# A change to a kernel

A Trainium2 kernel in Tile. Each change is traced through the code before it is run; then its result is given, and at the end why.

## The inputs

From the reference program:

~~~python
kernel_name = 'mk_conv_seq_d2_conv_nchw192_8c7def'
~~~

The reference program's inputs, by name, type and shape:

~~~text
x: float32 [16, 192, 56, 56]
L0_conv_norm1_g: float32 [192]
L0_conv_norm1_b: float32 [192]
L0_conv_qkv_w: float32 [192, 576]
L0_conv_qkv_b: float32 [576]
L0_conv_proj_w: float32 [192, 192]
L0_conv_proj_b: float32 [192]
L0_conv_rel_bias: float32 [169, 6]
L0_conv_norm2_g: float32 [192]
L0_conv_norm2_b: float32 [192]
L0_conv_fc1_w: float32 [192, 768]
L0_conv_fc1_b: float32 [768]
L0_conv_fc2_w: float32 [768, 192]
L0_conv_fc2_b: float32 [192]
L1_conv_w1: float32 [48, 192]
L1_conv_gamma: float32 [48]
L1_conv_beta: float32 [48]
L1_conv_running_mean: float32 [48]
L1_conv_running_var: float32 [48]
L1_conv_w2: float32 [1728, 48]
L1_conv_b2: float32 [1728]
L1_conv_bias: float32 [192]
~~~

## The kernel

This version passes the check below.

~~~python
from contextlib import ExitStack
import concourse.bass as bass
import concourse.tile as tile
from concourse import mybir
from concourse.masks import make_identity
from concourse._compat import with_exitstack
F32 = mybir.dt.float32
AF = mybir.ActivationFunctionType
ALU = mybir.AluOpType
AX = mybir.AxisListType
DIM, HEADS, HD = 192, 6, 32
C0, C1 = 128, 64
IMG = 56
NTOK = IMG * IMG
WS, SHIFT = 7, 3
NWIN = IMG // WS
N = WS * WS
T = WS * IMG
PW = 64 + N
HALF = IMG // 2
STEPS = NWIN // 2
HID = 4 * DIM
NFC = HID // 128
RED = DIM // 4
NTAP = 4
SCALE = HD ** -0.5
EPS = 1e-5
MASKED = -3.0e38
LAST = IMG - SHIFT
PR = 14
@with_exitstack
def tile_swin_then_dynamic_conv(
    ctx: ExitStack,
    tc: tile.TileContext,
    x,
    norm1_g,
    norm1_b,
    qkv_w,
    qkv_b,
    proj_w,
    proj_b,
    rel_bias,
    norm2_g,
    norm2_b,
    fc1_w,
    fc1_b,
    fc2_w,
    fc2_b,
    w1,
    gamma,
    beta,
    running_mean,
    running_var,
    w2,
    b2,
    conv_bias,
    win_mask,
    out,
):
    nc = tc.nc
    B = x.shape[0]
    NS = B * STEPS
    ctx.enter_context(nc.allow_non_contiguous_dma(reason="parameters, once"))
    const = ctx.enter_context(tc.tile_pool(name="const", bufs=1))
    xpool = ctx.enter_context(tc.tile_pool(name="xpool", bufs=3))
    work = ctx.enter_context(tc.tile_pool(name="work", bufs=2))
    one = ctx.enter_context(tc.tile_pool(name="one", bufs=1))
    small = ctx.enter_context(tc.tile_pool(name="small", bufs=4))
    psum = ctx.enter_context(tc.tile_pool(name="psum", bufs=1, space=bass.MemoryType.PSUM))
    def bank(name, k):
        return psum.tile([128, 512], F32, tag=f"bank{k}", name=name)
    def banks(name, k):
        return psum.tile([128, 2, 512], F32, tag=f"banks{k}", name=name)
    def mm(dst, lhs, rhs, start, stop):
        nc.tensor.matmul(dst, lhs, rhs, start=start, stop=stop, skip_group_check=True)
    def load_x(b):
        t0 = xpool.tile([128, IMG + 1, IMG], F32, tag="x0", name=f"x0_{b}")
        t1 = xpool.tile([128, HALF + 1, IMG], F32, tag="x1", name=f"x1_{b}")
        nc.sync.dma_start(t0[:, 1 : 1 + LAST], x[b, 0:C0, SHIFT:IMG])
        nc.sync.dma_start(t0[:, 1 + LAST : 1 + IMG], x[b, 0:C0, 0:SHIFT])
        nc.sync.dma_start(t1[0:64, 1 : 1 + HALF], x[b, C0:DIM, SHIFT : SHIFT + HALF])
        nc.sync.dma_start(t1[64:128, 1 : 1 + LAST - HALF], x[b, C0:DIM, SHIFT + HALF : IMG])
        nc.sync.dma_start(t1[64:128, 1 + LAST - HALF : 1 + HALF], x[b, C0:DIM, 0:SHIFT])
        return t0, t1
    images = {0: load_x(0)}
    ident = const.tile([128, 128], F32, tag="ident", name="ident")
    make_identity(nc, ident)
    eps_t = const.tile([128, 1], F32, tag="eps", name="eps_t")
    nc.vector.memset(eps_t, EPS)
    sel = const.tile([128, 3, 32], F32, tag="sel", name="sel")
    nc.vector.memset(sel, 0.0)
    nc.vector.memset(sel[:, 0], 1.0 / DIM)
    nc.vector.memset(sel[0:64, 1], 1.0 / DIM)
    nc.vector.memset(sel[64:128, 2], 1.0 / DIM)
    spread = const.tile([128, 128], F32, tag="spread", name="spread")
    nc.vector.memset(spread, 0.0)
    for p in range(0, 128, 32):
        nc.vector.memset(spread[p : p + 1], 1.0)
    ones = one.tile([128, 128], F32, tag="e", name="ones", bufs=4)
    nc.vector.memset(ones, 1.0 / DIM)
    def column(src, lo, name, n=128):
        t = const.tile([n, 1], F32, tag=name, name=name)
        nc.scalar.dma_start(t, src[lo : lo + n].rearrange("(p o) -> p o", o=1))
        return t
    def column2(src, name):
        t = const.tile([128, 1], F32, tag=name, name=name)
        for h in range(2):
            nc.scalar.dma_start(
                t[h * 64 : h * 64 + 64], src[C0:DIM].rearrange("(p o) -> p o", o=1)
            )
        return t
    def rows2(dst, src):
        for h in range(2):
            nc.scalar.dma_start(dst[h * 64 : h * 64 + 64], src[C0:DIM])
    g10, g11 = column(norm1_g, 0, "g10"), column2(norm1_g, "g11")
    be10, be11 = column(norm1_b, 0, "be10"), column2(norm1_b, "be11")
    g20, g21 = column(norm2_g, 0, "g20"), column2(norm2_g, "g21")
    be20, be21 = column(norm2_b, 0, "be20"), column2(norm2_b, "be21")
    f2b0, f2b1 = column(fc2_b, 0, "f2b0"), column2(fc2_b, "f2b1")
    pb0, pb1 = column(proj_b, 0, "pb0"), column2(proj_b, "pb1")
    cb0, cb1 = column(conv_bias, 0, "cb0"), column2(conv_bias, "cb1")
    def fold(raw0, raw1, g0, g1, dst0, dst1, n, name):
        nc.vector.tensor_scalar(dst0, raw0, g0, None, ALU.mult)
        nc.vector.tensor_scalar(dst1, raw1, g1, None, ALU.mult)
        half = n // 2
        pm = banks(f"{name}_m", 0)
        for c in range(2):
            cs = slice(c * half, (c + 1) * half)
            mm(pm[:, c, :half], ones, dst0[:, cs], True, False)
            mm(pm[:, c, :half], ones[0:64], dst1[0:64, cs], False, True)
        for d in (dst0, dst1):
            dv = d.rearrange("p (c n) -> p c n", c=2)
            nc.vector.tensor_tensor(dv, dv, pm[:, :, :half], ALU.subtract)
    def shift(dst, raw0, raw1, lo, n, be0, be1):
        mm(dst, raw0[:, lo : lo + n], be0, True, False)
        mm(dst, raw1[0:64, lo : lo + n], be1[0:64], False, True)
    raw = one.tile([128, 2, 3 * DIM], F32, tag="hid", name="raw")
    nc.scalar.dma_start(raw[:, 0], qkv_w[0:C0])
    rows2(raw[:, 1], qkv_w)
    eff = one.tile([128, 2, 3 * DIM], F32, tag="kbd", name="eff")
    fold(raw[:, 0], raw[:, 1], g10, g11, eff[:, 0], eff[:, 1], 3 * DIM, "fq")
    wqkv = const.tile([128, 2, 3 * DIM], F32, tag="wqkv", name="wqkv")
    for to, lo, n, s in (
        (0, 0, 128, SCALE),
        (128, DIM, 128, 1.0),
        (256, 128, 64, SCALE),
        (320, DIM + 128, 64, 1.0),
        (384, 2 * DIM, DIM, 1.0),
    ):
        nc.vector.tensor_scalar(
            wqkv[:, :, to : to + n], eff[:, :, lo : lo + n], s, None, ALU.mult
        )
    qkb = const.tile([128, 3], F32, tag="qkb", name="qkb")
    for dst, at, lo, n in ((0, 0, 0, 128), (1, 0, DIM, 128), (2, 0, 128, 64), (2, 64, DIM + 128, 64)):
        nc.scalar.dma_start(
            qkb[at : at + n, dst : dst + 1], qkv_b[lo : lo + n].rearrange("(p o) -> p o", o=1)
        )
    pq = bank("qkb_p", 0)
    shift(pq[:, 0:1], raw[:, 0], raw[:, 1], 0, 128, be10, be11)
    shift(pq[:, 1:2], raw[:, 0], raw[:, 1], DIM, 128, be10, be11)
    shift(pq[0:64, 2:3], raw[:, 0], raw[:, 1], 128, 64, be10, be11)
    shift(pq[64:128, 2:3], raw[:, 0], raw[:, 1], DIM + 128, 64, be10, be11)
    nc.vector.tensor_tensor(qkb, qkb, pq[:, 0:3], ALU.add)
    nc.vector.tensor_scalar(qkb[:, 0:1], qkb[:, 0:1], SCALE, None, ALU.mult)
    nc.vector.tensor_scalar(qkb[0:64, 2:3], qkb[0:64, 2:3], SCALE, None, ALU.mult)
    wp0 = const.tile([128, DIM], F32, tag="wp0", name="wp0")
    nc.scalar.dma_start(wp0, proj_w[0:C0])
    wp1 = const.tile([128, C0], F32, tag="wp1", name="wp1")
    rows2(wp1, proj_w[:, 0:C0])
    wp2 = const.tile([128, 128], F32, tag="wp2", name="wp2")
    nc.vector.memset(wp2, 0.0)
    for h in range(2):
        nc.scalar.dma_start(
            wp2[h * 64 : h * 64 + 64, h * 64 : h * 64 + 64], proj_w[C0:DIM, C0:DIM]
        )
    bv0, bv1 = column(qkv_b, 2 * DIM, "bv0"), column(qkv_b, 2 * DIM + 128, "bv1", 64)
    pv = bank("bv_p", 1)
    shift(pv[:, 0:1], raw[:, 0], raw[:, 1], 2 * DIM, 128, be10, be11)
    shift(pv[0:64, 1:2], raw[:, 0], raw[:, 1], 2 * DIM + 128, 64, be10, be11)
    nc.vector.tensor_tensor(bv0, bv0, pv[:, 0:1], ALU.add)
    nc.vector.tensor_tensor(bv1, bv1, pv[0:64, 1:2], ALU.add)
    pv = bank("pb_p", 0)
    mm(pv[:, 0:1], wp0[:, 0:C0], bv0, True, False)
    mm(pv[:, 0:1], wp1[0:64], bv1, False, True)
    for h in range(2):
        p = slice(h * 64, h * 64 + 64)
        mm(pv[p, 1:2], wp0[:, C0:DIM], bv0, True, False)
        mm(pv[p, 1:2], wp2[0:64, 0:64], bv1, False, True)
    nc.vector.tensor_tensor(pb0, pb0, pv[:, 0:1], ALU.add)
    nc.vector.tensor_tensor(pb1, pb1, pv[:, 1:2], ALU.add)
    rawf = one.tile([128, 2, HID], F32, tag="hid", name="rawf")
    nc.scalar.dma_start(rawf[:, 0], fc1_w[0:C0])
    rows2(rawf[:, 1], fc1_w)
    wf1 = const.tile([128, 2, HID], F32, tag="wf1", name="wf1")
    fold(rawf[:, 0], rawf[:, 1], g20, g21, wf1[:, 0], wf1[:, 1], HID, "ff")
    f1b = const.tile([128, NFC], F32, tag="f1b", name="f1b")
    nc.scalar.dma_start(f1b, fc1_b.rearrange("(f p) -> p f", p=128))
    pf = bank("f1b_p", 1)
    for f in range(NFC):
        shift(pf[:, f : f + 1], rawf[:, 0], rawf[:, 1], f * 128, 128, be20, be21)
    nc.vector.tensor_tensor(f1b, f1b, pf[:, :NFC], ALU.add)
    wf2 = const.tile([128, NFC, DIM], F32, tag="wf2", name="wf2")
    nc.scalar.dma_start(wf2, fc2_w.rearrange("(f p) n -> p f n", p=128))
    rel_r = work.tile([PW, N, HEADS], F32, tag="y", name="rel_r")
    nc.vector.memset(rel_r, 0.0)
    mask_t = one.tile([PW, 2, 2, N], F32, tag="prt", name="mask_t", bufs=4)
    nc.scalar.dma_start(mask_t, win_mask)
    side = 2 * WS - 1
    for j in range(2):
        for yq in range(WS):
            q = j * 64 + yq * WS
            nc.sync.dma_start(
                rel_r[q : q + WS].rearrange("p (y x) h -> p y (x h)", y=WS),
                bass.AP(
                    rel_bias.tensor,
                    yq * side * HEADS,
                    [[HEADS, WS], [side * HEADS, WS], [1, WS * HEADS]],
                ),
            )
    bias_t = const.tile([PW, 2, 2, HEADS, N], F32, tag="bias_t", name="bias_t")
    rel_hk = rel_r[:, ::-1, :].rearrange("p k h -> p h k")
    for r in range(2):
        for e in range(2):
            cut = mask_t[:, r, e, :].rearrange("p (o k) -> p o k", o=1)
            nc.vector.tensor_tensor(
                bias_t[:, r, e], rel_hk, cut.broadcast_to([PW, HEADS, N]), ALU.add
            )
    w1n = one.tile([RED, 3, 64], F32, tag="prt", name="w1n", bufs=4)
    nc.scalar.dma_start(w1n, w1.rearrange("r (k c) -> r k c", c=64))
    w1d = one.tile([RED, 2, 64], F32, tag="prt", name="w1d", bufs=4)
    for h in range(2):
        nc.vector.tensor_copy(w1d[:, h], w1n[:, 2])
    w1t = const.tile([128, 2, RED], F32, tag="w1t", name="w1t")
    pt = bank("w1p", 0)
    nc.tensor.transpose(
        pt[:, 0:RED], w1n[:, 0:2].rearrange("r k c -> r (k c)"), ident[:RED, :RED]
    )
    nc.tensor.transpose(pt[:, 64 : 64 + RED], w1d.rearrange("r k c -> r (k c)"), ident[:RED, :RED])
    nc.vector.tensor_copy(
        w1t, pt[:, 0:128].rearrange("p (k r) -> p k r", k=2)[:, :, 0:RED]
    )
    w2n = one.tile([128, 2, NTAP, RED], F32, tag="prt", name="w2n", bufs=4)
    w2v = w2.rearrange("(c t) r -> c t r", t=9)[:, 0:NTAP, :]
    b2t = const.tile([128, 2, NTAP], F32, tag="b2t", name="b2t")
    b2v = b2.rearrange("(c t) -> c t", t=9)[:, 0:NTAP]
    nc.scalar.dma_start(w2n[:, 0], w2v[0:C0])
    nc.scalar.dma_start(b2t[:, 0], b2v[0:C0])
    rows2(w2n[:, 1], w2v)
    rows2(b2t[:, 1], b2v)
    w2t = const.tile([RED, 2, NTAP, 128], F32, tag="w2t", name="w2t")
    for kc in range(2):
        pt = bank(f"w2p_{kc}", kc)
        for t in range(NTAP):
            nc.tensor.transpose(pt[:RED, t * 128 : (t + 1) * 128], w2n[:, kc, t, :], ident)
        nc.vector.tensor_copy(w2t[:, kc].rearrange("p t c -> p (t c)"), pt[:RED, :])
    ga, bt = column(gamma, 0, "ga", RED), column(beta, 0, "bt", RED)
    rm, rv = column(running_mean, 0, "rm", RED), column(running_var, 0, "rv", RED)
    bn_s = const.tile([RED, 1], F32, tag="bn_s", name="bn_s")
    bn_b = const.tile([RED, 1], F32, tag="bn_b", name="bn_b")
    nc.scalar.activation(bn_s, rv, AF.Sqrt, bias=eps_t[:RED])
    nc.vector.reciprocal(bn_s, bn_s)
    nc.vector.tensor_tensor(bn_s, bn_s, ga, ALU.mult)
    nc.vector.tensor_tensor(bn_b, rm, bn_s, ALU.mult)
    nc.vector.tensor_tensor(bn_b, bt, bn_b, ALU.subtract)
    nc.vector.tensor_scalar(bn_s, bn_s, 1.0 / NTOK, None, ALU.mult)
    kbd = one.tile([128, 3, NWIN, 4, N], F32, tag="kbd", name="kbd")
    vbd = const.tile([128, 2, NWIN, HEADS // 2, 64], F32, tag="vbd", name="vbd")
    prob = [
        const.tile([128, 2 * HEADS, 64], F32, tag=f"prob{i}", name=f"prob{i}") for i in range(4)
    ]
    win0 = const.tile([128, 2, NWIN, 64], F32, tag="win0", name="win0")
    win1 = const.tile([128, NWIN, 64], F32, tag="win1", name="win1")
    for t in [kbd, vbd, win0, win1] + prob:
        nc.gpsimd.memset(t, 0.0)
    def rows_of(i):
        x0, x1 = images[i // STEPS]
        s = (i % STEPS) * WS
        return (
            x0[:, 1:, :].rearrange("p (h r) c -> p h r c", h=2)[:, :, s : s + WS, :],
            x1[:, 1 + s : 1 + s + WS, :],
        )
    def flat_of(i):
        v0, v1 = rows_of(i)
        return v0.rearrange("p h r c -> p h (r c)"), v1.rearrange("p r c -> p (r c)")
    sqs, stats = {}, {}
    def norm_squares(key, i, side, engine):
        v0, v1 = flat_of(i)
        s0 = one.tile([128, 2, T], F32, tag=f"sq0{side}", name=f"sq0_{key}")
        s1 = one.tile([128, T], F32, tag=f"sq1{side}", name=f"sq1_{key}")
        if engine is nc.scalar:
            nc.scalar.activation(s0, v0, AF.Square)
            nc.scalar.activation(s1, v1, AF.Square)
        else:
            engine.tensor_tensor(s0, v0, v0, ALU.mult)
            engine.tensor_tensor(s1, v1, v1, ALU.mult)
        sqs[key] = s0, s1
    def norm_stats(key, i, side):
        v0, v1 = flat_of(i)
        s0, s1 = sqs.pop(key)
        st = bank(f"st_{key}", side)
        for k in range(2):
            for h in range(2):
                for at, u0, u1 in ((side * 64, v0, v1), ((1 - side) * 64, s0, s1)):
                    lhs, rhs = (sel[:, 0], u0[:, h]) if k == 0 else (sel[:, 1 + h], u1)
                    p = at + h * 32
                    mm(st[p : p + 32, :T], lhs, rhs, k == 0, k == 1)
        stats[side] = st
    def norm_devs(keys):
        sides = sorted(keys)
        d = one.tile([128, T], F32, tag="dev", name=f"dev_{keys[sides[0]]}")
        mean = {s: slice(s * 64, s * 64 + 64) for s in sides}
        var = {s: slice(64 - s * 64, 128 - s * 64) for s in sides}
        for s in sides:
            nc.scalar.activation(d[var[s]], stats[s][mean[s], :T], AF.Square)
        for s in sides:
            nc.vector.tensor_tensor(d[var[s]], stats[s][var[s], :T], d[var[s]], ALU.subtract)
        p = slice(0, 128) if len(sides) == 2 else var[sides[0]]
        nc.scalar.activation(d[p], d[p], AF.Sqrt, bias=eps_t[p])
        nc.vector.reciprocal(d[p], d[p])
        stats.clear()
        return d
    def norm_spread(keys, d):
        out = {}
        if 0 in keys:
            bs = [bank(f"bc{h}_{keys[0]}", h) for h in range(2)]
            for h in range(2):
                p = slice(64 + h * 32, 96 + h * 32)
                mm(bs[h][:, :T], spread[p], d[p], True, True)
            out[0] = one.tile([128, 2, T], F32, tag="sq00", name=f"dv_{keys[0]}")
        if 1 in keys:
            b2 = banks(f"bc_{keys[1]}", 0)
            for h in range(2):
                p = slice(h * 32, h * 32 + 32)
                mm(b2[:, h, :T], spread[p], d[p], True, True)
            out[1] = one.tile([128, 2, T], F32, tag="sq01", name=f"dv_{keys[1]}")
        if 0 in keys:
            for h in range(2):
                nc.vector.tensor_copy(out[0][:, h], bs[h][:, :T])
        if 1 in keys:
            nc.scalar.copy(out[1], b2[:, :, :T])
        return out
    def norm1_scale(i, dv):
        v0, v1 = rows_of(i)
        b4 = dv.rearrange("p h (r c) -> p h r c", c=IMG)
        w0 = win0[:, :, :, 0:N].rearrange("p h w (r c) -> p h r w c", c=WS)
        w1_ = win1[:, :, 0:N].rearrange("p w (r c) -> p r w c", c=WS)
        cut = WS - SHIFT
        for ws, cs, at, n in (
            (slice(0, NWIN - 1), slice(0, WS), SHIFT, NWIN - 1),
            (slice(NWIN - 1, NWIN), slice(0, cut), IMG - cut, 1),
            (slice(NWIN - 1, NWIN), slice(cut, WS), 0, 1),
        ):
            m = n * (cs.stop - cs.start)
            def wide(v):
                return v[..., at : at + m]
            for h in range(2):
                nc.gpsimd.tensor_tensor(
                    w0[:, h, :, ws, cs],
                    wide(v0[:, h]).rearrange("p r (w c) -> p r w c", w=n),
                    wide(b4[:, h]).rearrange("p r (w c) -> p r w c", w=n),
                    ALU.mult,
                )
            for h in range(2):
                p = slice(h * 64, h * 64 + 64)
                nc.gpsimd.tensor_tensor(
                    w1_[p, :, ws, cs],
                    wide(v1[p]).rearrange("p r (w c) -> p r w c", w=n),
                    wide(b4[p, h]).rearrange("p r (w c) -> p r w c", w=n),
                    ALU.mult,
                )
    def norm2_scale(i, dv):
        v0, v1 = flat_of(i)
        y0 = one.tile([128, 2, T], F32, tag="yn0", name=f"yn0_{i}")
        y1 = one.tile([128, T], F32, tag="yn1", name=f"yn1_{i}")
        nc.gpsimd.tensor_tensor(y0, v0, dv, ALU.mult)
        for h in range(2):
            p = slice(h * 64, h * 64 + 64)
            nc.gpsimd.tensor_tensor(y1[p], v1[p], dv[p, h], ALU.mult)
        return y0, y1
    def long(dst, w, cols, r0, start):
        for h in range(2):
            mm(dst[h], w[:, 0, cols], r0[h], start, not start)
    def short(dst, w, cols, r1, start):
        for h in range(2):
            p = slice(h * 64, h * 64 + 64)
            mm(dst[h], w[p, 1, cols], r1[p], start, not start)
    def attention_qk(i):
        r0 = [win0[:, h, :, 0:N] for h in range(2)]
        r1 = win1[:, :, 0:N]
        q4 = one.tile([128, 2, T], F32, tag="q4", name=f"q4_{i}")
        q2 = one.tile([128, T], F32, tag="q2", name=f"q2_{i}")
        ps, dsts = [], []
        for name, k in (("q", 1), ("k", 2), ("e", 0)):
            p = banks(f"p{name}_{i}", k)
            ps.append(p)
            dsts.append([p[:, h, :T].rearrange("p (w t) -> p w t", t=N) for h in range(2)])
        for m in range(3):
            long(dsts[m], wqkv, slice(m * 128, (m + 1) * 128), r0, True)
        for m in range(3):
            short(dsts[m], wqkv, slice(m * 128, (m + 1) * 128), r1, False)
        pq, pk, pe = ps
        nc.scalar.activation(q4, pq[:, :, :T], AF.Identity, bias=qkb[:, 0:1])
        for h in range(4):
            p = slice(h * HD, (h + 1) * HD)
            nc.vector.tensor_scalar(
                kbd[p, 0:2, :, h, :],
                pk[p, :, :T].rearrange("p h (w t) -> p h w t", t=N),
                qkb[p, 1:2],
                None,
                ALU.add,
            )
        for a in range(2):
            nc.scalar.activation(
                q2[a * 64 : a * 64 + 64], pe[0:64, a, :T], AF.Identity, bias=qkb[0:64, 2:3]
            )
            for h in range(2):
                p = slice(64 + h * HD, 64 + (h + 1) * HD)
                g = a * 2 + h
                nc.scalar.activation(
                    kbd[g * HD : (g + 1) * HD, 2, :, g, :],
                    pe[p, a, :T].rearrange("p (w t) -> p w t", t=N),
                    AF.Identity,
                    bias=qkb[p, 2:3],
                )
        return q4, q2
    def attention_v(i):
        pvs = [banks(f"pv_{i}_{blk}", k) for blk, k in ((0, 2), (1, 0))]
        def at(blk, e, h):
            return pvs[blk][:, h, e * 256 : e * 256 + DIM]
        def whole(blk, start):
            for e in range(2):
                ws = slice(4 * blk + 2 * e, 4 * blk + 2 * e + 2)
                for h in range(2):
                    lhs = win0[:, h, ws, :].rearrange("p w t -> p (w t)")
                    mm(at(blk, e, h), lhs, wqkv[:, 0, 2 * DIM :], start and e == 0, not start)
        def rest(blk, start):
            for e in range(2):
                ws = slice(4 * blk + 2 * e, 4 * blk + 2 * e + 2)
                for h in range(2):
                    p = slice(h * 64, h * 64 + 64)
                    lhs = win1[p, ws, :].rearrange("p w t -> p (w t)")
                    mm(at(blk, e, h), lhs, wqkv[p, 1, 2 * DIM :], start and e == 0, not start)
        whole(0, True)
        rest(0, False)
        rest(1, True)
        whole(1, False)
        return pvs
    def attention_v_out(pvs):
        for blk, pv in enumerate(pvs):
            src = pv.rearrange("p h (w n) -> p h w n", w=2)[:, :, :, 0:DIM]
            src = src.rearrange("p h w (g j d) -> p h w g j d", j=2, d=HD)
            for s in range(2):
                for j in range(2):
                    for h in range(2):
                        dst = vbd[j * 64 : j * 64 + N, h].rearrange(
                            "p (b w s) g (j d) -> p b w s g j d", b=2, s=2, j=2
                        )[:, blk, :, s, :, j, :]
                        f = src[s * 64 : s * 64 + N, h, :, :, j, :]
                        if j == 0:
                            nc.vector.tensor_copy(dst, f)
                        else:
                            nc.scalar.copy(dst, f)
    def attention_scores(i, q4, q2):
        last = i % STEPS == STEPS - 1
        es, ehs = [], []
        def add(wp):
            sc = banks(f"sc_{i}_{wp}", (1, 2, 0, 1)[wp])
            for g in range(4):
                a, heads = g % 2, slice(0, 4 * N) if g < 2 else slice(4 * N, 6 * N)
                for s in range(2):
                    w = wp * 2 + s
                    m = 64 - s * (64 - N)
                    cols = slice(w * N, w * N + m)
                    if g < 2:
                        lhs, rhs = q4[:, a, cols], kbd[:, a, w]
                    else:
                        lhs, rhs = q2[:, cols], kbd[:, 2, w, 2 * a : 2 * a + 2]
                    mm(
                        sc[s * 64 : s * 64 + m, a, heads],
                        lhs,
                        rhs.rearrange("p h t -> p (h t)"),
                        True,
                        True,
                    )
            e = one.tile([PW, 2, HEADS * N], F32, tag="e", name=f"e_{i}_{wp}", bufs=4)
            rel = bias_t[:, :, int(wp == 3)].rearrange("p r h k -> p r (h k)")
            if not last:
                rel = rel[:, 0:1, :].broadcast_to([PW, 2, HEADS * N])
            nc.vector.tensor_tensor(e, sc[:PW, :, : HEADS * N], rel, ALU.add)
            es.append(e)
            ehs.append(e.rearrange("p a (h k) -> p (a h) k", k=N))
        def top(wp):
            t = small.tile([PW, 2 * HEADS, 1], F32, tag="top", name=f"top_{i}_{wp}")
            nc.vector.tensor_reduce(t, ehs[wp], AX.X, ALU.max)
            nc.vector.tensor_tensor(
                ehs[wp], ehs[wp], t.broadcast_to([PW, 2 * HEADS, N]), ALU.subtract
            )
            nc.scalar.activation(es[wp], es[wp], AF.Exp)
        def share(wp):
            t = small.tile([PW, 2 * HEADS, 1], F32, tag="tot", name=f"tot_{i}_{wp}")
            nc.vector.tensor_reduce(t, ehs[wp], AX.X, ALU.add)
            nc.vector.reciprocal(t, t)
            nc.gpsimd.tensor_tensor(
                prob[wp][:PW, :, 0:N], ehs[wp], t.broadcast_to([PW, 2 * HEADS, N]), ALU.mult
            )
        add(0)
        add(1)
        top(0)
        add(2)
        top(1)
        add(3)
        top(2)
        share(0)
        top(3)
        for wp in range(1, 4):
            share(wp)
    def attention_turn(i, wp):
        pt = banks(f"pt_{i}_{wp}", wp % 2)
        for a in range(2):
            for g in range(3):
                h = a * HEADS + 2 * g
                nc.tensor.transpose(
                    pt[:, a, g * PW : (g + 1) * PW],
                    prob[wp][:PW, h : h + 2, :].rearrange("p h k -> p (h k)"),
                    ident[:PW, :PW],
                )
        prt = one.tile([128, 2, 3 * PW], F32, tag="prt", name=f"prt_{i}_{wp}", bufs=4)
        nc.scalar.copy(prt, pt[:, :, : 3 * PW])
        return prt
    def attention_weigh(po, po1, wp, prt):
        for s in range(2):
            w = wp * 2 + s
            for a, g in ((0, 0), (0, 1), (1, 0), (1, 1), (0, 2), (1, 2)):
                o = po[:, a] if g < 2 else po1
                at = (g if g < 2 else a) * 64
                mm(
                    o[at : at + 64, w * N : (w + 1) * N],
                    vbd[:, a, w, g, :],
                    prt[:, a, g * PW + s * 64 : g * PW + s * 64 + N],
                    True,
                    True,
                )
    def attention_values(i, prts):
        po, po1 = banks(f"po_{i}", 0), bank(f"po1_{i}", 1)
        for wp in range(4):
            attention_weigh(po, po1, wp, prts[wp])
        o = one.tile([128, 3, WS, NWIN, WS], F32, tag="o", name=f"o_{i}")
        for k, src in enumerate((po[:, 0], po[:, 1], po1)):
            nc.scalar.copy(
                o[:, k].rearrange("p r w c -> p w r c"),
                src[:, :T].rearrange("p (w r c) -> p w r c", r=WS, c=WS),
            )
        return o.rearrange("p k r w c -> p k (r w c)")
    def project(i, o):
        pp1, pp = bank(f"pp1_{i}", 0), banks(f"pp_{i}", 1)
        for a in range(2):
            p = slice(a * 64, a * 64 + 64)
            mm(pp[:, a, :T], wp1[p], o[p, 2], True, False)
        for a in range(2):
            mm(pp1[a * 64 : a * 64 + 64, :T], wp0[:, C0:DIM], o[:, a], True, False)
        mm(pp1[:, :T], wp2, o[:, 2], False, True)
        for a in range(2):
            mm(pp[:, a, :T], wp0[:, 0:C0], o[:, a], False, True)
        v0, v1 = rows_of(i)
        q1 = pp1[:, :T].rearrange("p (r c) -> p r c", c=IMG)
        q0 = pp[:, :, :T].rearrange("p h (r c) -> p h r c", c=IMG)
        rolls = ((0, IMG - SHIFT, SHIFT), (IMG - SHIFT, IMG, 0))
        for lo, hi, to in rolls:
            xs = v1[:, :, to : to + hi - lo]
            nc.vector.scalar_tensor_tensor(xs, q1[:, :, lo:hi], pb1, xs, ALU.add, ALU.add)
        for a in range(2):
            for lo, hi, to in rolls:
                xs = v0[:, a, :, to : to + hi - lo]
                nc.vector.scalar_tensor_tensor(xs, q0[:, a, :, lo:hi], pb0, xs, ALU.add, ALU.add)
    def mlp_first(i, yn, hid, between):
        y0, y1 = [yn[0][:, h] for h in range(2)], yn[1]
        phs, dsts = {}, {}
        def cols(f):
            return slice(f * 128, (f + 1) * 128)
        def take(f):
            phs[f] = banks(f"ph_{i}_{f}", (1, 2, 0)[f % 3])
            dsts[f] = [phs[f][:, h, :T] for h in range(2)]
        def gelu(f):
            nc.scalar.activation(hid[:, f], phs[f][:, :, :T], AF.Gelu, bias=f1b[:, f : f + 1])
        for f in range(3):
            take(f)
            long(dsts[f], wf1, cols(f), y0, True)
        for f in range(3):
            short(dsts[f], wf1, cols(f), y1, False)
            gelu(f)
        for f in range(3, NFC):
            take(f)
            short(dsts[f], wf1, cols(f), y1, True)
        between()
        for f in range(3, NFC):
            long(dsts[f], wf1, cols(f), y0, False)
            gelu(f)
    def mlp_second(i, hid, turn):
        pf1, pf = bank(f"pf1_{i}", 0), banks(f"pf_{i}", 2)
        for f in range(NFC):
            for a in range(2):
                mm(
                    pf1[a * 64 : a * 64 + 64, :T],
                    wf2[:, f, C0:DIM],
                    hid[:, f, a],
                    f == 0,
                    f == NFC - 1,
                )
        for f in range(NFC):
            for a in range(2):
                mm(pf[:, a, :T], wf2[:, f, 0:C0], hid[:, f, a], f == 0, f == NFC - 1)
            if f >= 2:
                turn(f - 2)
        return pf1, pf
    sums = {}
    def mlp_out(i, pf1, pf):
        b, s = divmod(i, STEPS)
        if s == 0:
            sums[b] = small.tile([128, 2, STEPS], F32, tag="sums", name=f"sums_{b}")
        v0, v1 = flat_of(i)
        nc.vector.scalar_tensor_tensor(
            v1, pf1[:, :T], f2b1, v1, ALU.add, ALU.add, accum_out=sums[b][:, 1, s : s + 1]
        )
        nc.vector.scalar_tensor_tensor(
            v0, pf[:, :, :T], f2b0, v0, ALU.add, ALU.add, accum_out=sums[b][:, 0, s : s + 1]
        )
    def taps_pool(b):
        pooled = small.tile([128, 2, 1], F32, tag="pooled", name=f"pooled_{b}")
        nc.vector.tensor_reduce(pooled, sums.pop(b), AX.X, ALU.add)
        x0, x1 = images[b]
        nc.gpsimd.tensor_copy(x0[:, 0, :], x0[:, IMG, :])
        nc.vector.tensor_copy(x1[0:64, 0, :], x1[64:128, HALF, :])
        nc.vector.tensor_copy(x1[64:128, 0, :], x1[0:64, HALF, :])
        return pooled
    def taps_first(b, pooled):
        pt = bank(f"t_{b}", 1)
        for kc in range(2):
            mm(pt[:RED, 0:1], w1t[:, kc, :], pooled[:, kc, :], kc == 0, kc == 1)
        tt = small.tile([RED, 1], F32, tag="tt", name=f"tt_{b}")
        nc.scalar.activation(tt, pt[:RED, 0:1], AF.Relu, bias=bn_b, scale=bn_s)
        return tt
    def taps_second(b, tt):
        pw = bank(f"w_{b}", 1)
        for kc in range(2):
            for t in range(NTAP):
                c = kc * NTAP + t
                mm(pw[:, c : c + 1], w2t[:, kc, t, :], tt, True, True)
        wt = small.tile([128, 2, NTAP], F32, tag="wt", name=f"wt_{b}")
        nc.vector.tensor_tensor(
            wt, pw[:, : 2 * NTAP].rearrange("p (k t) -> p k t", t=NTAP), b2t, ALU.add
        )
        return wt
    def conv_begin(b, wt, n):
        kc, lo = (0, n * PR) if n < 4 else (1, (n - 4) * PR)
        y = work.tile([128, PR, IMG], F32, tag="y", name=f"y_{b}_{n}")
        nc.scalar.activation(
            y,
            images[b][kc][:, lo : lo + PR],
            AF.Identity,
            bias=(cb0, cb1)[kc],
            scale=wt[:, kc, 1:2],
        )
        return y
    def conv_rest(b, wt, n, y):
        kc, lo = (0, n * PR) if n < 4 else (1, (n - 4) * PR)
        xk, cb = images[b][kc], (cb0, cb1)[kc]
        up, cur = xk[:, lo : lo + PR], xk[:, lo + 1 : lo + 1 + PR]
        def tap(t, dst, src):
            nc.vector.scalar_tensor_tensor(
                dst, src, wt[:, kc, t : t + 1], dst, ALU.mult, ALU.add
            )
        tap(0, y[:, :, 1:], up[:, :, : IMG - 1])
        tap(2, y[:, :, : IMG - 1], up[:, :, 1:])
        if n in (3, 5):
            p = slice(0, 128) if kc == 0 else slice(64, 128)
            nc.vector.tensor_copy(
                y[p, LAST - 3 * PR, :], cb[p].broadcast_to([p.stop - p.start, IMG])
            )
        tap(3, y[:, :, 1:], cur[:, :, : IMG - 1])
        halves = [(slice(0, 128), slice(0, C0), lo)]
        if kc:
            halves = [(slice(h * 64, h * 64 + 64), slice(C0, DIM), lo + h * HALF) for h in range(2)]
        for p, c, at in halves:
            k = min(PR, LAST - at)
            nc.sync.dma_start(out[b, c, at + SHIFT : at + SHIFT + k], y[p, 0:k])
            if k < PR:
                nc.sync.dma_start(out[b, c, 0 : PR - k], y[p, k:PR])
    yns, convs, qs = {}, [], {}
    ctx.enter_context(tc.manual_schedule())
    def has(i):
        return 0 <= i < NS
    norm_squares("1_0", 0, 0, nc.gpsimd)
    for i in range(-1, NS + 2):
        if (i + 2) % STEPS == 0 and 0 < (i + 2) // STEPS < B:
            b = (i + 2) // STEPS
            images[b] = load_x(b)
        keys = {}
        if has(i + 1):
            keys[0] = f"1_{i + 1}"
            norm_stats(keys[0], i + 1, 0)
        if has(i - 1):
            keys[1] = f"2_{i - 1}"
            norm_stats(keys[1], i - 1, 1)
        dev = norm_devs(keys) if keys else None
        taps = convs[-1] if convs and "pooled" in convs[-1] else None
        def first_tap():
            if taps:
                taps["tt"] = taps_first(taps["b"], taps.pop("pooled"))
        hid = None
        if has(i - 2):
            hid = one.tile([128, NFC, 2, T], F32, tag="hid", name=f"hid_{i - 2}")
            mlp_first(i - 2, yns.pop(i - 2), hid, first_tap)
        else:
            first_tap()
        dvs = norm_spread(keys, dev) if keys else {}
        if 0 in keys:
            norm1_scale(i + 1, dvs[0])
        if has(i):
            attention_scores(i, *qs.pop(i))
        ys = []
        if convs and "wt" in convs[0]:
            c = convs[0]
            ys = [(c, c["n"] + k, conv_begin(c["b"], c["wt"], c["n"] + k)) for k in range(2)]
        prts = []
        def turn(wp):
            if has(i):
                prts.append(attention_turn(i, wp))
        if hid is not None:
            mlp_out(i - 2, *mlp_second(i - 2, hid, turn))
        else:
            for wp in range(4):
                turn(wp)
        if has(i + 2):
            norm_squares(f"1_{i + 2}", i + 2, 0, nc.gpsimd)
        if 1 in keys:
            yns[i - 1] = norm2_scale(i - 1, dvs[1])
        o = attention_values(i, prts) if has(i) else None
        for c, n, y in ys:
            conv_rest(c["b"], c["wt"], n, y)
            c["n"] = n + 1
            if n == 5:
                convs.pop(0)
        if has(i + 1):
            qs[i + 1] = attention_qk(i + 1)
        if taps:
            taps["wt"] = taps_second(taps["b"], taps.pop("tt"))
        if o is not None:
            project(i, o)
            norm_squares(f"2_{i}", i, 1, nc.scalar)
        if has(i + 1):
            attention_v_out(attention_v(i + 1))
        if has(i - 2) and (i - 2) % STEPS == STEPS - 1:
            b = (i - 2) // STEPS
            convs.append({"b": b, "n": 0, "pooled": taps_pool(b)})
    c = convs.pop()
    wt = taps_second(c["b"], taps_first(c["b"], c["pooled"]))
    for n in range(6):
        conv_rest(c["b"], wt, n, conv_begin(c["b"], wt, n))
_INS = [
    "x",
    "L0_conv_norm1_g",
    "L0_conv_norm1_b",
    "L0_conv_qkv_w",
    "L0_conv_qkv_b",
    "L0_conv_proj_w",
    "L0_conv_proj_b",
    "L0_conv_rel_bias",
    "L0_conv_norm2_g",
    "L0_conv_norm2_b",
    "L0_conv_fc1_w",
    "L0_conv_fc1_b",
    "L0_conv_fc2_w",
    "L0_conv_fc2_b",
    "L1_conv_w1",
    "L1_conv_gamma",
    "L1_conv_beta",
    "L1_conv_running_mean",
    "L1_conv_running_var",
    "L1_conv_w2",
    "L1_conv_b2",
    "L1_conv_bias",
]
_OUTS = [((16, DIM, IMG, IMG), "float32")]
def _window_masks():
    import numpy as np
    late = np.arange(WS) >= WS - SHIFT
    ys, xs = np.repeat(late, WS), np.tile(late, WS)
    m = np.zeros((PW, 2, 2, N), np.float32)
    for s in range(2):
        for row in range(2):
            for pair in range(2):
                cut = np.zeros((N, N), bool)
                if row:
                    cut |= ys[:, None] != ys[None, :]
                if pair and s:
                    cut |= xs[:, None] != xs[None, :]
                m[s * 64 : s * 64 + N, row, pair] = np.where(cut, np.float32(MASKED), 0)
    return m
def kernel(**inputs):
    import numpy as _np
    import concourse.bacc as _bacc
    import concourse.tile as _tile
    from concourse import mybir as _mybir
    from concourse.bass_utils import run_bass_kernel_spmd as _run
    nc = _bacc.Bacc("TRN2", target_bir_lowering=False, num_devices=1)
    arrays, args = {}, []
    for name, value in [(n, inputs[n]) for n in _INS] + [("win_mask", _window_masks())]:
        a = _np.ascontiguousarray(value)
        arrays[f"in_{name}_dram"] = a
        args.append(
            nc.dram_tensor(
                f"in_{name}_dram", a.shape, _mybir.dt.from_np(a.dtype), kind="ExternalInput"
            ).ap()
        )
    for i, (shape, dtype) in enumerate(_OUTS):
        dt = _mybir.dt.from_np(_np.dtype(dtype))
        args.append(nc.dram_tensor(f"out_{i}_dram", shape, dt, kind="ExternalOutput").ap())
    with _tile.TileContext(nc) as tc:
        tile_swin_then_dynamic_conv(tc, *args)
    r = _run(nc, [arrays], core_ids=[0])
    return r.results[0]["out_0_dram"]
~~~

## The check

Each version is built for the chip and then run in the instruction-level simulator with its race detector on. The run must end, and the outputs must be finite and agree with the reference within bounds. A version can fail by a data race, a semaphore race, a deadlock, NaN or inf, wrong values, a read of memory that it has not written, or a refusal by the build. The simulator fills memory that was never written with NaN and refuses most reads of bytes that still belong to an earlier tile. Tile gives a tile its slot at its first write; tiles of one tag take their slots in the order in which the code first writes them, while other ready work may be reordered; a deadlock over slots is found when the kernel is built.

## Change 1, to the kernel above

~~~diff
--- before.py
+++ after.py
@@ -263,7 +263,7 @@
     nc.vector.tensor_tensor(bn_b, rm, bn_s, ALU.mult)
     nc.vector.tensor_tensor(bn_b, bt, bn_b, ALU.subtract)
     nc.vector.tensor_scalar(bn_s, bn_s, 1.0 / NTOK, None, ALU.mult)
-    kbd = one.tile([128, 3, NWIN, 4, N], F32, tag="kbd", name="kbd")
+    kbd = one.tile([128, 3, NWIN, 2, N], F32, tag="kbd", name="kbd")
     vbd = const.tile([128, 2, NWIN, HEADS // 2, 64], F32, tag="vbd", name="vbd")
     prob = [
         const.tile([128, 2 * HEADS, 64], F32, tag=f"prob{i}", name=f"prob{i}") for i in range(4)
@@ -403,7 +403,7 @@
         for h in range(4):
             p = slice(h * HD, (h + 1) * HD)
             nc.vector.tensor_scalar(
-                kbd[p, 0:2, :, h, :],
+                kbd[p, 0:2, :, h % 2, :],
                 pk[p, :, :T].rearrange("p h (w t) -> p h w t", t=N),
                 qkb[p, 1:2],
                 None,
@@ -417,7 +417,7 @@
                 p = slice(64 + h * HD, 64 + (h + 1) * HD)
                 g = a * 2 + h
                 nc.scalar.activation(
-                    kbd[g * HD : (g + 1) * HD, 2, :, g, :],
+                    kbd[g * HD : (g + 1) * HD, 2, :, h, :],
                     pe[p, a, :T].rearrange("p (w t) -> p w t", t=N),
                     AF.Identity,
                     bias=qkb[p, 2:3],
@@ -465,23 +465,23 @@
         es, ehs = [], []
         def add(wp):
             sc = banks(f"sc_{i}_{wp}", (1, 2, 0, 1)[wp])
-            for g in range(4):
-                a, heads = g % 2, slice(0, 4 * N) if g < 2 else slice(4 * N, 6 * N)
-                for s in range(2):
-                    w = wp * 2 + s
-                    m = 64 - s * (64 - N)
-                    cols = slice(w * N, w * N + m)
-                    if g < 2:
-                        lhs, rhs = q4[:, a, cols], kbd[:, a, w]
-                    else:
-                        lhs, rhs = q2[:, cols], kbd[:, 2, w, 2 * a : 2 * a + 2]
-                    mm(
-                        sc[s * 64 : s * 64 + m, a, heads],
-                        lhs,
-                        rhs.rearrange("p h t -> p (h t)"),
-                        True,
-                        True,
-                    )
+            for g in range(3):
+                for r in range(2):
+                    a = r if g != 1 else 1 - r
+                    pair = r if g < 2 else 2
+                    p = slice(r * 64, r * 64 + 64)
+                    for s in range(2):
+                        w = wp * 2 + s
+                        m = 64 - s * (64 - N)
+                        cols = slice(w * N, w * N + m)
+                        lhs = q4[p, a, cols] if g < 2 else q2[p, cols]
+                        mm(
+                            sc[s * 64 : s * 64 + m, a, pair * 2 * N : (pair + 1) * 2 * N],
+                            lhs,
+                            kbd[p, a if g < 2 else 2, w].rearrange("p h t -> p (h t)"),
+                            True,
+                            True,
+                        )
             e = one.tile([PW, 2, HEADS * N], F32, tag="e", name=f"e_{i}_{wp}", bufs=4)
             rel = bias_t[:, :, int(wp == 3)].rearrange("p r h k -> p r (h k)")
             if not last:
~~~

### Trace

1. The hunks.
- Hunk 1: `kbd` goes from [128, 3, NWIN, 4, N] to [128, 3, NWIN, 2, N], tag "kbd", pool `one`.
- Hunk 2: the VectorE key write for heads 0-3 uses slot `h % 2`, partitions unchanged.
- Hunk 3: the ScalarE key write for heads 4-5 uses slot `h` in place of `g`.
- Hunk 4: `add` issues 12 matmuls of K=64 and 98 columns, from partitions 0-63 or 64-127, into `sc` (tags banks1, banks2, banks0, banks1), in place of 8 matmuls of K=128.

2. Space. `kbd` needs 3·8·2·49·4 = 9408 bytes a partition, down from 18816. `eff` shares the tag at 2·576·4 = 4608 bytes, so the slot is 9408. SBUF shrinks and no PSUM tile changes.

3. Layout of `kbd[:, 0:2]`. The write is `kbd[p, 0:2, :, h % 2, :]` with `p = slice(h * HD, (h + 1) * HD)`.
- h=0: partitions 0-31, slot 0.
- h=1: partitions 32-63, slot 1.
- h=2: partitions 64-95, slot 0.
- h=3: partitions 96-127, slot 1.
The output shape is [32, 2, 8, 49], equal to the input from `pk`. Do heads 0 and 2 overwrite each other in slot 0? Their partitions are disjoint, so both survive. Each 64-partition half is a two-head block diagonal.

4. Layout of `kbd[:, 2]`. With `g = a * 2 + h`, the write is `kbd[g * HD : (g + 1) * HD, 2, :, h, :]`.
- a=0: head 4 on 0-31, slot 0; head 5 on 32-63, slot 1.
- a=1: head 4 on 64-95, slot 0; head 5 on 96-127, slot 1.
`q2[a * 64 : a * 64 + 64]` holds the queries of half a, heads 4 and 5, on the same partitions. Slot indices stay within 0..1.

5. Are the off-diagonal blocks written? `for t in [kbd, vbd, win0, win1] + prob: nc.gpsimd.memset(t, 0.0)` zeroes the whole new shape once. The later writes touch only the diagonal blocks listed in steps 3 and 4, on every trip, so the zeros persist and nothing unwritten is read.

6. The groups of `add`, by hand.
- g=0, r=0: a=0, pair 0, p=0-63, columns 0:98, bank half 0.
- g=0, r=1: a=1, pair 1, p=64-127, columns 98:196, bank half 1.
- g=1, r=0: a=1, pair 0, p=0-63, columns 0:98, bank half 1.
- g=1, r=1: a=0, pair 1, p=64-127, columns 98:196, bank half 0.
- g=2, r=0: a=0, pair 2, p=0-63, columns 196:294, bank half 0.
- g=2, r=1: a=1, pair 2, p=64-127, columns 196:294, bank half 1.
All six (a, pair) cases occur once. For pair 1, `q4[64:128, a]` holds heads 2 and 3, and `kbd[64:128, a, w]` gives head 2 in slot 0 and head 3 in slot 1, so columns 98:147 and 147:196 hold heads 2 and 3, the order `bias_t` expects. For g=2, a equals r, which matches step 4. The values are the same dot products as before, with zero rows dropped.

7. Coverage and bounds. s=0 gives m=64, partitions 0-63; s=1 gives m=49, partitions 64-112. With columns 0:294 in both banks, the read `sc[:PW, :, : HEADS * N]` is fully written. Query columns: wp=0 reads 0:64 and 49:98; wp=1 reads 98:162 and 147:196; wp=3 reads 294:358 and 343:392, ending at T=392. `lhs` and `rhs` both start at partition r·64 and have 64 partitions. Every matmul has start and stop true, and the Trainium skill, "PSUM — Partial Sum Buffer", states that such a matmul clears bits and not data, so earlier columns keep their sums.

8. Row tiles. The old matmuls used all 128 rows. The new ones sit in row tile 0 (r=0) or row tile 64 (r=1). The same page warns that two TensorE writes from different row tiles of one tiling mode into one bank and quadrant collide, while different column tiles may share a bank. Tile gives two TensorE instructions queue order only. The question is whether two such writes can be in flight together.

9. The issue sequence for one `add`, as (row tile, bank half, output partitions):
- M1 (0, 0, 0-63), M2 (0, 0, 64-112)
- M3 (64, 1, 0-63), M4 (64, 1, 64-112)
- M5 (0, 1, 0-63), M6 (0, 1, 64-112)
- M7 (64, 0, 0-63), M8 (64, 0, 64-112)
- M9 (0, 0, 0-63), M10 (0, 0, 64-112)
- M11 (64, 1, 0-63), M12 (64, 1, 64-112)
The line `a = r if g != 1 else 1 - r` puts the two row tiles of one g in different banks. Across g it does the reverse: g=0 ends on bank half 1 from row tile 64, and g=1 opens on bank half 1 from row tile 0. The same happens at M8 to M9 on bank half 0.

10. Neighbours. M4 and M5 share bank half 1 from different row tiles, but M4 writes quadrants 2-3 and M5 quadrants 0-1; that pair alone is in different quadrants. M3 and M5 share bank half 1 and quadrants 0-1, from row tiles 64 and 0. So do M4 and M6 on quadrants 2-3, and M7 with M9, M8 with M10 on bank half 0.

11. Does the one matmul between them separate the pair? The Trainium skill, "TensorE: Matmul & The Clock Gate", states that matmuls start and end in program order, and that matmuls on different tiles of the array run together with starts about 4 ns apart. M3, M4, M5 and M6 occupy tiles (64,0), (64,64), (0,0) and (0,64): four distinct tiles. M4 therefore need not wait for M3 to finish, nor M5 for either. M5 can stream its 98 columns while M3 still writes the same bank and quadrants. In-order ending does not prevent that overlap. The columns differ (98:196 against 0:98), so there is no data dependency, and no semaphore or other engine's instruction stands between them under `tc.manual_schedule()`. The hazard is open.

12. Comparison with the unchanged code. `short`, `rest` and the first loop of `project` send row tile h to bank half h. Where a bank changes row tile, as from M2 to M7, full contention for the same array tiles lies between; from M3 to M5 it does not, by step 11.

13. Remaining places. Tile orders the `kbd` writes in `attention_qk(i + 1)` after the reads in `attention_scores(i)` through the tile's access history. No tag, slot count or order of first writes changes, so no new slot cycle arises.

14. Weighing. Layout, coverage, space and values close in steps 2-7 and 13. The open fault is the PSUM bank conflict between row tiles, fixed in program order and first met at i=0, wp=0, between M3 and M5. Whether the build or the simulator reports it first is not shown by the printed lines. The version is forecast to fail by a data race on a bank of `sc`.

Verdict before the run: it fails with a data race (chance of passing: 35 in 100).

### Result

The version failed with a data race.

~~~text
PsumBankConflict: PSUM bank conflict (core 0): PE WRITE(sc_0_0_457) and the earlier PE WRITE(sc_0_0_457) both use PSUM bank 5, partitions 0-31, and nothing orders them: the earlier instruction is PE instruction #99 and engine PE is only synchronized with PE instructions through #94. PSUM collision: two Tensor Engine matmuls from different row tiles (stationary operands at SBUF partitions 64 and 0, tiling mode 64x64) write the same PSUM bank quadrant (partitions 0-63 and 0-63) without ordering. The PE array runs different row tiles of one tiling mode concurrently; on trn2 this is NRT error 1004 (PSUM_COLLISION) at 4 or more fp32 columns per matmul and silently wrong sums at 1-2 columns.
Prior Instruction I-460 :  PE Matmult out=[dt.float32@sc_0_0_457_set+610:[[1024, 64], [1, 98]]] in=[dt.float32@kbd_303_set+151312:[[2352, 64], [1, 98]], dt.float32@q4_0_362_set+50568:[[784, 64], [1, 64]]] start_tensor_calc=True stop_tensor_calc=True tile_size=(64, 64) tile_position=(64, 0) 
Current Instruction I-462 :  PE Matmult out=[dt.float32@sc_0_0_457_set+512:[[1024, 64], [1, 98]]] in=[dt.float32@kbd_303_set+784:[[2352, 64], [1, 98]], dt.float32@q4_0_362_set+392:[[784, 64], [1, 64]]] start_tensor_calc=True stop_tensor_calc=True tile_size=(64, 64) tile_position=(0, 0) 
~~~

## Trying a fix

Steps 9 to 11 of the trace found this fault. I-460 is M3 (kbd at partition 64) and I-462 is M5 (partition 0); both write bank 5, partitions 0-63, of sc_0_0, at columns 98 and 0. The repair must give each row tile its own bank.

~~~diff
--- before.py
+++ after.py
@@ -469,5 +469,5 @@
                 for r in range(2):
                     a = r if g != 1 else 1 - r
-                    pair = r if g < 2 else 2
+                    k = a if g < 2 else 2
                     p = slice(r * 64, r * 64 + 64)
                     for s in range(2):
@@ -477,5 +477,5 @@
                         lhs = q4[p, a, cols] if g < 2 else q2[p, cols]
                         mm(
-                            sc[s * 64 : s * 64 + m, a, pair * 2 * N : (pair + 1) * 2 * N],
+                            sc[s * 64 : s * 64 + m, r, k * 2 * N : (k + 1) * 2 * N],
                             lhs,
                             kbd[p, a if g < 2 else 2, w].rearrange("p h t -> p (h t)"),
@@ -487,5 +487,14 @@
             if not last:
                 rel = rel[:, 0:1, :].broadcast_to([PW, 2, HEADS * N])
-            nc.vector.tensor_tensor(e, sc[:PW, :, : HEADS * N], rel, ALU.add)
+            for r in range(2):
+                hs = slice(r * 2 * N, (r + 1) * 2 * N)
+                nc.vector.tensor_tensor(
+                    e[:, :, hs],
+                    sc[:PW, r, : 4 * N].rearrange("p (a n) -> p a n", a=2),
+                    rel[:, :, hs],
+                    ALU.add,
+                )
+            hs = slice(4 * N, 6 * N)
+            nc.vector.tensor_tensor(e[:, :, hs], sc[:PW, :, hs], rel[:, :, hs], ALU.add)
             es.append(e)
             ehs.append(e.rearrange("p a (h k) -> p (a h) k", k=N))
~~~

Row tile r now writes only bank half r, so no bank of sc mixes row tiles. Each half holds its head pair for a=0, then a=1, then pair 2 with a=r, covering columns 0:294. Three adds restore the old order of e, so bias, softmax and prob stay unchanged. Tile sizes do not grow. The risks are slicing the broadcast rel and a second conflict that the first one hid; both look small. Chance of passing: 88 in 100.

The patched version passed the check.

The run confirms that one bank half per row tile clears the conflict, and that slicing the broadcast `rel` builds; it was not run on a chip. The patch cures the fault and adds no wait between the matmuls. It keeps the two-head `kbd` and gives up the single `ALU.add` per `sc` tile for three. "The repair must give each row tile its own bank" is too strong: a wait between the conflicting writers would also order them.

## Why change 1 failed

The rule comes from the Trainium skill, "PSUM — Partial Sum Buffer": unordered TensorE writes from different row tiles of one tiling mode into one bank and quadrant collide, and disjoint columns do not help. A chip would be harmed too (not run). Before the change every score matmul used all 128 rows, so `sc` saw no separate row tiles and queue order was enough.

The trace in hindsight. Steps 10 and 11 decided it, with the banks, partitions and columns that steps 6 and 9 gave. Step 12 rested on a guess: "full contention for the same array tiles lies between" is an inference about order, not a wait, and its example, M2 to M7, writes partitions 64-112 against 0-63. The same-quadrant pairs there are M1 with M7 and M2 with M8. No wait separates them either, and no printed message says whether they can overlap; the patched version sends them to different banks. The failing run settles that one intervening matmul does not order the pair. The pass of the patched version bears out the `kbd` layout and products of steps 3-6; the failing version's own placement of the sums in `sc` was never compared with the reference.

To carry over. When a change splits full-height matmuls into ones that use only some of the array's rows (here, operands that start at partition 0 or 64), list the row tile, PSUM bank and output quadrants of every matmul in the group, not only neighbours. Two row tiles of one tiling mode may write the same bank and quadrant only if something orders the writers, such as a wait; disjoint columns do not help.
